# A change to a kernel

A Trainium2 kernel in raw Bass. Each change is traced through the code before it is run; then its result is given, and at the end why.

## The inputs

From the reference program:

~~~python
kernel_name = 'mk_dlrm_tower_d1_rec_r8_31a26a'
~~~

The reference program's inputs, by name, type and shape:

~~~text
r_dense: float32 [2048, 128]
ids: int32 [2048, 26]
tbl_0: float32 [12500, 128]
tbl_1: float32 [12500, 128]
tbl_2: float32 [1000, 128]
tbl_3: float32 [1250, 128]
tbl_4: float32 [12500, 128]
tbl_5: float32 [12500, 128]
tbl_6: float32 [1000, 128]
tbl_7: float32 [1000, 128]
tbl_8: float32 [1250, 128]
tbl_9: float32 [12500, 128]
tbl_10: float32 [1000, 128]
tbl_11: float32 [125000, 128]
tbl_12: float32 [12500, 128]
tbl_13: float32 [12500, 128]
tbl_14: float32 [1250, 128]
tbl_15: float32 [12500, 128]
tbl_16: float32 [1000, 128]
tbl_17: float32 [12500, 128]
tbl_18: float32 [1250, 128]
tbl_19: float32 [1000, 128]
tbl_20: float32 [1000, 128]
tbl_21: float32 [1000, 128]
tbl_22: float32 [1000, 128]
tbl_23: float32 [1000, 128]
tbl_24: float32 [1000, 128]
tbl_25: float32 [1000, 128]
W_top1: float32 [479, 512]
b_top1: float32 [512]
W_top2: float32 [512, 256]
b_top2: float32 [256]
W_top3: float32 [256, 1]
~~~

## The kernel

This version passes the check below. Parts that the changes do not touch are left out, as marked.

~~~python
from contextlib import ExitStack
import concourse.bass as bass
from concourse import mybir
F32 = mybir.dt.float32
F32R = mybir.dt.float32r
F16 = mybir.dt.float16
I32 = mybir.dt.int32
U32 = mybir.dt.uint32
ALU = mybir.AluOpType
ACT = mybir.ActivationFunctionType
P = 128
ONEHOT = 10
RING = 4
MAX_ROUND = 4
BLOCKS = 4
def plan(table_rows):
    nt = len(table_rows)
    least = min(table_rows)
    small = [f for f in range(nt) if table_rows[f] == least]
    first = ONEHOT - 7
    onehot = sorted(small[-7:] + small[:first])
    runs = []
# ... lines 23 to 31 left out
    def triu(n, m):
        return n * nv - n * (n + 1) // 2 + m - n - 1
# ... lines 34 to 44 left out
def dlrm_tower(nc, r_dense, ids, tables, W1, b1, W2, b2, W3, out):
    B, NT = ids.shape
    D = r_dense.shape[1]
    F1, F2 = W1.shape[1], W2.shape[1]
    NV = NT + 1
    HALF = (NV - 1) // 2
    PAIRS = NV * HALF
    TILES = B // P
    UNITS = TILES // 2
    END = UNITS - 1
    Q = 2 * P
    NJ, NI = 4, P // 4
    F1C, F2C = F1 // P, F2 // P
    PC = -(-PAIRS // P)
    MC = NV // PC
    KP = MC * HALF
    K = ONEHOT
    FIRST = ((1, 0), (3, 2), (5, 4), (6, 7), (8,), (9,))
    SECOND = ((0,), (2,), (6, 7), (4,), (8, 9), (1,), (3,), (5,))
    LOW = (0, 1, 2, 3, 4)
    HIGH = (8, 9, 5, 6, 7)
    LAST = ((0, 1), (2, 3), (4,))
    PARKED = {0: 0, 1: 1, 2: 2, 3: 3, 4: 4, 8: 5, 9: 6, 5: 2, 6: 3, 7: 4}
    PLACES = 5
    WHOLE = (1, 3, 5)
    LEADING = (0, 1, 2, 3, 4, 6, 5, 7, 8, 9)
    IDS_PLACE = 7
    onehot, rounds = plan([t.shape[0] for t in tables])
    NR = len(rounds)
# ... lines 74 to 76 left out
    V = tables[onehot[0]].shape[0]
    CH = 8
    VP = V // CH
# ... lines 80 to 83 left out
    STORED = 16 * NJ
    SHUFFLED = 16 * (PC + 1)
    WEIGHTS = 16 * (len(w1_pieces) + 5)
    dots = nc.dram_tensor("dots", (2, NV, NV, Q), F32, kind="Internal").ap()
    dots_last = nc.dram_tensor("dots_last", (2, NV, NV, P), F32, kind="Internal").ap()
    ids_rows = nc.dram_tensor("ids_rows", (K, B), F16, kind="Internal").ap()
    with ExitStack() as ctx:
        def sb(name, shape, dt):
            return ctx.enter_context(nc.sbuf_tensor(name, shape, dt))
        def psum(name, shape, dt):
            return ctx.enter_context(nc.psum_tensor(name, shape, dt))
        def sem(name):
            return ctx.enter_context(nc.semaphore(name))
        T = sb("T", [P, 3, P, NV], F32)
# ... lines 98 to 122 left out
        def table_at(region, first):
            return region[:, first:first + CH * D].rearrange("p (c d) -> p c d", c=CH)
# ... lines 125 to 131 left out
        gram_ps = psum("gram_ps", [P, 2, 512], F32)
# ... lines 133 to 151 left out
        numbers_ready = sem("numbers_ready")
# ... lines 153 to 162 left out
        hot_ready = sem("hot_ready")
        hot_looked = sem("hot_looked")
        turned = sem("turned")
        look_free = sem("look_free")
        dense_ready = sem("dense_ready")
        steps_ready = sem("steps_ready")
        gram_done = sem("gram_done")
        gram_free = sem("gram_free")
        l1_done = sem("l1_done")
# ... lines 172 to 177 left out
        def second(u):
            return 1 + u % 2
        def T_tile(u, l):
            return T[:, l * second(u)]
        def T_unit(u):
            return T[:, 0:second(u) + 1:second(u)]
        def looks(u):
            if u < 2:
                return (FIRST, SECOND)[u]
            return LAST if u == END else tuple((k,) for k in (HIGH, LOW)[u % 2])
        def wide(u, k):
            return 0 < u < END and (u > 1 or k in LOW)
        def hands(u):
            return [(k, h) for g in looks(u) for k in g for h in range(2 if wide(u, k) else 1)]
        def hands_before(u):
            return sum(len(hands(v)) for v in range(u))
        def by_steps(u, at):
            return u >= 3 and at not in (3, 9)
        def look_count(u, k):
            return hands_before(u) + max(i for i, (kk, _) in enumerate(hands(u)) if kk == k) + 1
        def in_unit(u):
            return [k for g in looks(u) for k in g]
        def ids_place(u, k):
            i = in_unit(u).index(k)
            if u == 1 and i < PLACES:
                return i, 1, max(look_count(0, 2 * i), look_count(0, 2 * i + 1))
            if u <= 2:
                return i % PLACES, u + 1 if u == 2 else 2, look_count(1, in_unit(1)[i + (PLACES if u == 2 else -PLACES)])
            return i, u + 1, look_count(u - 1, in_unit(u - 1)[i])
        splits = [k for k in in_unit(0) if k not in WHOLE] + list(WHOLE)
        def hi_count(k):
            return LEADING.index(k) + 1
        def lo_count(k):
            return splits.index(k) + 1
        def cycle(u):
            if u == 0:
                return [("turn", 0, 1, 0), ("turn", 0, 1, 1), ("look", 1, 0), ("turn", 0, 1, 2), ("look", 1, 1),
                        ("turn", 0, 1, 3), ("turn", 0, 1, 4), ("look", 1, 2), ("look", 1, 3),
                        ("turn", 1, 0, 0), ("look", 1, 4), ("turn", 1, 0, 1), ("turn", 1, 0, 2), ("look", 1, 5),
                        ("turn", 1, 0, 3), ("look", 1, 6), ("turn", 1, 0, 4), ("look", 1, 7)]
            return ([("turn", u, 1, 0), ("look", u + 1, 0), ("look", u + 1, 1), ("turn", u, 1, 1),
                     ("turn", u, 1, 2), ("look", u + 1, 2), ("turn", u, 1, 3), ("turn", u, 1, 4)]
                    + [("look", u + 1, g) for g in range(3, len(looks(u + 1)))]
                    + [("turn", u + 1, 0, r) for r in range(NR)])
        START = [("look", 0, 0), ("look", 0, 1), ("turn", 0, 0, 0), ("look", 0, 2), ("turn", 0, 0, 1),
                 ("look", 0, 3), ("turn", 0, 0, 2), ("look", 0, 4), ("turn", 0, 0, 3), ("turn", 0, 0, 4),
                 ("look", 0, 5)]
        order = list(START)
        for u in range(END):
            order += cycle(u)
        order += [("turn", END, 1, r) for r in range(NR)]
        use_of = {key: i for i, key in enumerate(order)}
        assert NR == 5 and K == 10 and len(use_of) == len(order) == sum(len(looks(u)) + 2 * NR for u in range(UNITS))
        assert all(sorted(HIGH)[i] == LOW[-1] + 1 + i for i in range(PLACES))
        def bank_of(key):
            return use_of[key] % RING
        def spread_bank(j):
            return [mlp_ps[:, 1].rearrange("p f q -> p (f q)"), gram_ps[:, 0], gram_ps[:, 1],
                    mlp_ps[:, 0].rearrange("p f q -> p (f q)"), look_ps[:, 3]][j]
        def ids_bank(g):
            return [mlp_ps[:, 1].rearrange("p f q -> p (f q)"), gram_ps[:, 0], gram_ps[:, 1],
                    mlp_ps[:, 0].rearrange("p f q -> p (f q)")][g]
        def l1_order(u):
            return (2, 3, 0, 1) if u == END - 1 else (0, 1, 2, 3)
        def last_l1(l, f):
            if l == 0:
                return look_ps[:, f // 2, f % 2 * P:(f % 2 + 1) * P]
            return [mlp_ps[:, 0, 0], mlp_ps[:, 1, 0], gram_ps[:, 0], gram_ps[:, 1]][f][:, 0:P]
        def last_l2(l):
            return look_ps[:, 2 + l, 0:F2]
        def dots_store(rows_dram, j, first, end):
            at = 64 * (j // 2) + NV * (j % 2)
            return (rows_dram.rearrange("m n (j i) -> m n j i", j=NJ)[:, :, j],
                    gram[at:at + NV, j % 2, :, first:end])
        def pairs_load(rows_dram, c, dst):
            samples, step = rows_dram.shape[2], NV + 1
            count = min(MC, NV - 1 - MC * c)
            src = rows_dram.rearrange("m n s -> (m n s)")[(MC * c * step + 1) * samples:
                                                          ((MC * c + count) * step + 1) * samples]
            src = src.rearrange("(m x) -> m x", m=count)[:, 0:HALF * samples]
            return dst[0:count * HALF], src.rearrange("m (k s) -> m k s", k=HALF)
        def far_load(rows_dram, dst):
            first, step = (NV - HALF) * NV, NV + 1
            return (dst[KP - HALF:KP],
                    rows_dram.rearrange("m n s -> (m n) s")[first:first + (HALF - 1) * step + 1:step])
        def pieces(u, l):
            ends = [9, 18, 27, NI] if u == END and l == 1 else [6, 14, 23, NI]
            return list(zip([0] + ends, ends))
        def last_pairs(l, c):
            return pairs[0:KP, END % 2, c, l * P:(l + 1) * P]
        block = ctx.enter_context(nc.Block())
        @block.sync
        def _(sp):
            def load_raw(k):
                if k not in WHOLE and in_turn.index(k) >= len(raw_slots):
                    sp.wait_ge(lo_ready, in_turn.index(k) - len(raw_slots) + 1)
                src = tables[onehot[k]].rearrange("(p c) d -> p c d", c=CH)
                sp.dma_start(raw[k][0:VP16], src[0:VP16]).then_inc(raw_landed[k], 16)
                sp.dma_start(raw[k][VP16:VP], src[VP16:VP]).then_inc(raw_landed[k], 16)
            def load_dense(u, l):
                t = 2 * u + l
                if u > 0:
                    sp.wait_ge(turned, NR * (t - 1))
                sp.dma_start(rows[:, l, place[0], :], dense_v[:, t, :]).then_inc(dense_landed[l], 16)
            def load_ids_near(u, first, end):
                for k in in_unit(u)[first:end]:
                    place, _, used = ids_place(u, k)
                    cols = 2 * Q if wide(u, k) else Q
                    sp.wait_ge(hot_ready, used)
                    sp.dma_start(ids_near[:, place, 0:cols], ids_rows[k:k + 1, u * Q:u * Q + cols]
                                 .to_broadcast([P, cols])).then_inc(ids_near_landed[place], 16)
            def load_pair_weights(c):
                for w_row, cnt, chunk, r, step in w1_pieces:
                    if chunk == c:
                        sp.dma_start(w1[r:r + step * (cnt - 1) + 1:step, c, :], W1[w_row:w_row + cnt, :]
                                     ).then_inc(weights_landed, 16)
            def load_small_weights():
                sp.dma_start(w1[:, PC, :], W1[PAIRS:PAIRS + D, :]).then_inc(weights_landed, 16)
                with nc.allow_non_contiguous_dma(reason="a few hundred words"):
                    sp.dma_start(bias1[:], b1.rearrange("(c p) -> p c", p=P)).then_inc(weights_landed, 16)
                sp.dma_start(w3[:], W3.rearrange("f o -> o f").to_broadcast([P, F2])).then_inc(weights_landed, 16)
                sp.dma_start(bias2[:], b2.rearrange("(o f) -> o f", o=1).to_broadcast([P, F2])).then_inc(weights_landed, 16)
            def shuffle(u):
                if u >= 2:
                    sp.wait_ge(shuffled[u % 2], SHUFFLED * (u // 2))
                sp.wait_ge(gram_free, 2 * BLOCKS * (u + 1))
                for j in range(NJ):
                    sp.dma_start(*dots_store(dots[u % 2], j, 0, 2 * NI)).then_inc(dots_stored, 16)
                if u + 2 < UNITS:
                    load_ids_near(u + 2, *((0, 2) if u == 0 else (4, 5)))
                if u >= 2:
                    sp.wait_ge(l1_done, 2 * (u - 1))
                sp.wait_ge(dots_stored, STORED * (u + 1))
                for c in range(PC):
                    sp.dma_start(*pairs_load(dots[u % 2], c, pairs[0:KP, u % 2, c])).then_inc(shuffled[u % 2], 16)
                sp.dma_start(*far_load(dots[u % 2], pairs[0:KP, u % 2, PC - 1])).then_inc(shuffled[u % 2], 16)
            def shuffle_last(l, groups, chunks):
                sp.wait_ge(gram_free, BLOCKS * (2 * END + l + 1))
                for j in groups:
                    sp.dma_start(*dots_store(dots_last[l], j, l * NI, (l + 1) * NI)).then_inc(dots_last_stored[l], 16)
                if l == 0:
                    sp.wait_ge(l1_done, 2 * (END - 1))
                sp.wait_ge(dots_last_stored[l], STORED)
                for c in chunks:
                    sp.dma_start(*pairs_load(dots_last[l], c, last_pairs(l, c))).then_inc(shuffled_last[l][c], 16)
                if l == 0:
                    sp.dma_start(*far_load(dots_last[l], last_pairs(l, PC - 1))).then_inc(shuffled_last[l][PC - 1], 16)
# ... lines 325 to 363 left out
        @block.gpsimd
        def _(pool):
            nc.gpsimd.memset(ident[:], 0.0).then_inc(ident_zero, 1)
            pool.wait_ge(ident_zero, 1)
            nc.gpsimd.affine_select(out=ident[:], in_=ident[:], compare_op=ALU.not_equal, fill=1.0, base=0,
                                    pattern=[[-1, P]], channel_multiplier=1).then_inc(ident_ready, 1)
            nc.gpsimd.iota(minus_row[:], pattern=[[0, 1]], base=0, channel_multiplier=-CH,
                           allow_small_or_imprecise_dtypes=True).then_inc(minus_row_ready, 1)
            nc.gpsimd.iota(numbers[:], pattern=[[1, CH]], base=0, channel_multiplier=CH,
                           allow_small_or_imprecise_dtypes=True).then_inc(numbers_ready, 1)
            def progress(u):
                def looked(hand):
                    return hot_looked, hands_before(u + 1) + min(hand, len(hands(u + 1)))
                t = 2 * u
                return [(gram_done, BLOCKS * t + 1), (gram_done, BLOCKS * t + 2), looked(1), looked(2),
                        (gram_done, BLOCKS * t + 3), (gram_done, BLOCKS * t + 4), looked(3), looked(4),
                        (turned, NR * (t + 1) + 2), (l1_done, 2 * u - 1), (turned, NR * (t + 1) + 3),
                        looked(5), looked(6), (turned, NR * (t + 1) + 5), (l1_done, 2 * u),
                        (gram_done, BLOCKS * t + 5), (gram_done, BLOCKS * t + 6), looked(7), looked(8),
                        (gram_done, BLOCKS * t + 7), (gram_done, BLOCKS * t + 8), looked(9), looked(10),
                        (turned, NR * (t + 2) + 3), (turned, NR * (t + 2) + 5)]
            def keep_pace(t, r):
                u, l = t // 2 - 1, t % 2
                if t == 0:
                    if r == 4:
                        pool.wait_ge(hot_looked, 2)
                elif t == 1:
                    pool.wait_ge(hot_looked, (2, 4, 6, 8, 9)[r])
                elif t == 2:
                    if r == 1:
                        pool.wait_ge(gram_done, 3)
                    else:
                        pool.wait_ge(hot_looked, (10, 0, 12, 14, 16)[r])
                elif t == 3:
                    if r == 1:
                        pool.wait_ge(gram_done, 6)
                    else:
                        pool.wait_ge(hot_looked, (17, 0, 19, 21, 22)[r])
                else:
                    step = (5, 8, 10, 13, 16, 17, 20, 23, 26, 28)[NR * l + r] - (6, 5, 4, 2, 1, 0)[u - 1]
                    steps_u = progress(u) + (progress(u + 1) if u + 1 < END else [])
                    pool.wait_ge(*steps_u[max(0, min(step, len(steps_u) - 1))])
            def gather(t):
                if t == 0:
                    pool.wait_ge(ids_first_landed, 16)
                if t == 1:
                    pool.wait_ge(ids_landed, 16)
                index = ids_first if t == 0 else ids_all[:, t]
                for r in range(NR):
                    if t >= 2:
                        pool.wait_ge(turned, NR * (t - 2) + r + 1)
                    if t == 1 and r == 2:
                        pool.wait_ge(ids_rows_stored, 16)
                    for i, n in enumerate(rounds[r]):
                        if n == 0:
                            continue
                        if i == (1 if r < NR - 1 else 2):
                            keep_pace(t, r)
                        pool.indirect_dma_start(
                            rows[:, t % 2, place[n], :], None, tables[n - 1],
                            bass.IndirectOffsetOnAxis(ap=index[:, n - 1:n].bitcast(U32), axis=0),
                        ).then_inc(rows_landed[t % 2][r], 16)
# ... lines 426 to 428 left out
        def _(dve):
            def split(k):
                dve.wait_ge(hi_ready, hi_count(k))
                if k in WHOLE:
                    dve.wait_ge(hot_looked, look_count(0, k))
                for c in range(0, CH, 2):
                    minus = nc.vector.tensor_tensor(tab_lo[:VP, k, c:c + 2], raw[k][:VP, c:c + 2],
                                                    tab_hi[:VP, k, c:c + 2].bitcast(F32), ALU.subtract)
                minus.then_inc(lo_ready, 1)
            def compare(u, at):
                k, h = hands(u)[at]
                count = hands_before(u) + at
                slot = count % 2
                if u == 0:
                    dve.wait_ge(ids_relative, k // 2 * 2 + 2)
                else:
                    place, loads, _ = ids_place(u, k)
                    dve.wait_ge(ids_near_landed[place], 16 * loads)
                if count >= 2:
                    dve.wait_ge(hot_looked, count - 1)
                elif count == 1:
                    dve.wait_ge(zeros_used, 1)
                if u == 1 and at == 0:
                    dve.wait_ge(numbers_ready, 1)
                if u == 3 and at == 0:
                    dve.wait_ge(steps_ready, 1)
                first, cols = (4 * h, 2 * Q) if wide(u, k) else (0, Q)
                parts = CH * Q // cols
                rows_hot = hot[:VP, slot].rearrange("p c q -> p (c q)").rearrange("p (c q) -> p c q", q=cols)
                if u == 0:
                    near = ids_near[:VP, k // 2, k % 2 * Q:(k % 2 + 1) * Q]
                    for c in range(CH):
                        eq = nc.vector.tensor_scalar(rows_hot[:, c], near, float(c), None, ALU.is_equal)
                elif by_steps(u, at):
                    near = ids_near[:VP, place, 0:cols].rearrange("p (c q) -> p c q", c=1).to_broadcast([VP, parts, cols])
                    eq = nc.vector.tensor_tensor(rows_hot, near, steps[:VP, first:first + parts].rearrange(
                        "p (c q) -> p c q", q=1).to_broadcast([VP, parts, cols]), ALU.is_equal)
                else:
                    for c in range(parts):
                        eq = nc.vector.tensor_scalar(rows_hot[:, c], ids_near[:VP, place, 0:cols],
                                                     numbers[:VP, first + c:first + c + 1], None, ALU.is_equal)
                eq.then_inc(hot_ready, 1)
            def dense_out(u, l):
                if u >= 2:
                    dve.wait_ge(l1_done, 2 * (u - 1))
                dve.wait_ge(look_free, use_of["turn", u, l, dense_round] + 1)
                if u == END:
                    dst = dense[:, u % 2, l * P:(l + 1) * P].rearrange("p (g s i) -> p g s i", g=2, s=2)
                else:
                    dst = dense[:, u % 2].rearrange("p (g s l i) -> p l g s i", g=2, s=2, l=2)[:, l]
                nc.vector.tensor_copy(dst, T_tile(u, l)[:, :, 0].rearrange("p (g i s) -> p g s i", g=2, s=2)
                                      ).then_inc(dense_ready, 1)
            def gram_out(u, l, parts=range(BLOCKS)):
                if u == 0 and l == 0:
                    dve.wait_ge(lo_ready, len(in_turn))
                if u > 0 and l == 0 and 0 in parts:
                    dve.wait_ge(dots_stored, STORED * u)
                for b in parts:
                    first, end = pieces(u, l)[b]
                    dve.wait_ge(gram_done, BLOCKS * (2 * u + l) + b + 1)
                    nc.vector.tensor_copy(gram[:, :, :, l * NI + first:l * NI + end],
                                          gram_ps[:, b % 2, 0:2 * (end - first) * NV]
                                          .rearrange("p (i s n) -> p s n i", s=2, n=NV)).then_inc(gram_free, 1)
            def y_out(u):
                if u == 0:
                    dve.wait_ge(weights_landed, WEIGHTS)
                dve.wait_ge(l2_done, u + 1)
                sums = mlp_ps[:, 0]
                nc.vector.tensor_tensor(sums, sums, bias2[:].rearrange("p (l f) -> p l f", l=1).to_broadcast([P, 2, F2]),
                                        ALU.add).then_inc(biased, 1)
                dve.wait_ge(biased, u + 1)
                for l in range(2):
                    nc.vector.scalar_tensor_tensor(sums[:, l], sums[:, l], 0.0, w3[:], ALU.max, ALU.mult,
                                                   accum_out=y[:, 2 * u + l:2 * u + l + 1]).then_inc(y_ready, 1)
            def last_y_out(l):
                dve.wait_ge(l2_done, UNITS + l)
                if l == 0:
                    nc.vector.tensor_tensor(last_l2(l), last_l2(l), bias2[:], ALU.add).then_inc(biased, 1)
                    dve.wait_ge(biased, UNITS)
                nc.vector.scalar_tensor_tensor(last_l2(l), last_l2(l), 0.0, w3[:], ALU.max, ALU.mult,
                                               accum_out=y[:, 2 * END + l:2 * END + l + 1]).then_inc(y_ready, 1)
            nc.vector.memset(ids_hot[:, K * TILES:], 0.0).then_inc(ids_hot_ready, 1)
            nc.vector.memset(hot[:VP, 1, 0:2].bitcast(F32), 0.0).then_inc(zeros_ready, 1)
            dve.wait_ge(ident_ready, 1)
            nc.vector.tensor_copy(ident_half, ident[0:K, 0:K].rearrange("p (k o) -> p k o", o=1).to_broadcast([K, K, P])
                                  ).then_inc(ident_half_ready, 1)
            dve.wait_ge(ids_landed, 16)
            ids_hot_v = ids_hot[:, 0:K * TILES].rearrange("p (t k) -> p t k", k=K)
            nc.vector.tensor_copy(ids_hot_v[:, :, 0:1], ids_all[:, :, onehot[0]:onehot[0] + 1]).then_inc(ids_hot_ready, 1)
# ... lines 518 to 529 left out
            for at in range(6, K):
                if at > 6:
                    split(in_unit(0)[at])
                compare(0, at)
            dve.wait_ge(ids_t_ready, UNITS)
            dve.wait_ge(numbers_ready, 1)
            nc.vector.tensor_copy(steps, numbers[:]).then_inc(steps_ready, 1)
            compare(1, 0)
            dense_out(0, 0)
            gram_out(0, 0, (0, 1))
            compare(1, 1)
            gram_out(0, 0, (2, 3))
            split(WHOLE[0])
            for at in range(2, 9):
                compare(1, at)
            dense_out(0, 1)
            gram_out(0, 1, (0, 1))
            compare(1, 9)
            gram_out(0, 1, (2, 3))
            split(WHOLE[1])
            compare(1, 10)
            split(WHOLE[2])
            for at in range(11, 15):
                compare(1, at)
            compare(2, 0)
            dense_out(1, 0)
            compare(2, 1)
            for u in range(1, END):
                gram_out(u, 0, (0, 1))
                compare(u + 1, 2)
                compare(u + 1, 3)
                gram_out(u, 0, (2, 3))
                for at in range(4, min(8, len(hands(u + 1)))):
                    compare(u + 1, at)
                dense_out(u, 1)
                if u + 1 < END:
                    gram_out(u, 1, (0, 1))
                    compare(u + 1, 8)
                    compare(u + 1, 9)
                    gram_out(u, 1, (2, 3))
                    compare(u + 2, 0)
                    compare(u + 2, 1)
                else:
                    gram_out(u, 1)
                dense_out(u + 1, 0)
                y_out(u - 1)
            gram_out(END, 0)
            dense_out(END, 1)
            gram_out(END, 1)
            y_out(END - 1)
            last_y_out(0)
            last_y_out(1)
        @block.scalar
        def _(act):
            def hi_out(k):
                act.wait_ge(raw_landed[k], 32)
                nc.scalar.copy(tab_hi[:VP, k], raw[k][:VP]).then_inc(hi_ready, 1)
            def spread_out(j):
                act.wait_ge(ids_spread, j + 1)
                nc.scalar.activation(ids_near[:VP, j], spread_bank(j)[:VP], ACT.Identity, bias=minus_row[:VP]
                                     ).then_inc(ids_relative, 2)
            def look_out(u, g):
                if g == 0 and u > 0:
                    act.wait_ge(gram_done, BLOCKS * (2 * u - 1))
                ks = sorted(looks(u)[g])
                act.wait_ge(hot_looked, max(look_count(u, k) for k in ks))
                n0 = onehot[ks[0]] + 1
                src = look_ps[:, bank_of(("look", u, g))]
                if len(ks) == 1:
                    now = nc.scalar.copy(T_unit(u)[:, :, :, n0], src[:, 0:Q].rearrange("p (l q) -> p l q", l=2))
                    if wide(u, ks[0]):
                        if u > 1 and g >= 2:
                            act.wait_ge(unparked, u - 1)
                        now = nc.scalar.copy(park[:, PARKED[ks[0]]], src[:, Q:2 * Q])
                else:
                    n1 = onehot[ks[1]] + 1
                    now = nc.scalar.copy(T_unit(u)[:, :, :, n0:n1 + 1:n1 - n0].rearrange("p l q n -> p n l q"),
                                         src.rearrange("p (n l q) -> p n l q", n=2, l=2))
                now.then_inc(look_free, 1)
            def unpark(u):
                act.wait_ge(look_free, use_of["look", u - 1, len(looks(u - 1)) - 1] + 1)
                sets = [(5, 6, 7, 8, 9)] if u % 2 else [(0,), (1, 2), (3, 4)]
                for ks in sets:
                    n, at, cnt = onehot[ks[0]] + 1, PARKED[ks[0]], len(ks)
                    now = nc.scalar.copy(T_unit(u)[:, :, :, n:n + cnt].rearrange("p l q n -> p n l q"),
                                         park[:, at:at + cnt].rearrange("p n (l q) -> p n l q", l=2))
                now.then_inc(unparked, 1)
            def turn_out(u, l, r):
                n, cnt = rounds[r][0], len(rounds[r])
                act.wait_ge(turned, NR * (2 * u + l) + r + 1)
                if r == dense_round and u > 0:
                    act.wait_ge(dense_ready, 2 * u - 1 + l)
                nc.scalar.copy(T_tile(u, l)[:, :, n:n + cnt].rearrange("p q n -> p n q"),
                               look_ps[:, bank_of(("turn", u, l, r)), 0:cnt * P].rearrange("p (n q) -> p n q", n=cnt)
                               ).then_inc(look_free, 1)
            def h1_out(u, half):
                if u == 0 and half == 0:
                    act.wait_ge(weights_landed, WEIGHTS)
                act.wait_ge(l1_done, 2 * u + half + 1)
                if u > 0 and half == 0:
                    act.wait_ge(l2_done, u)
                for f in l1_order(u)[half * F1C // 2:(half + 1) * F1C // 2]:
                    by_sample = h1[:, f].rearrange("p (l g i s) -> p g s l i", l=2, g=2, s=2)
                    by_pair = mlp_ps[:, f // 2, f % 2].rearrange("p (g s l i) -> p g s l i", g=2, s=2, l=2)
                    for g in range(2):
                        relu = nc.scalar.activation(by_sample[:, g], by_pair[:, g], ACT.Relu, bias=bias1[:, f:f + 1])
                    relu.then_inc(h1_ready, 1)
            def last_h1_out(l):
                for step in range(F1C if l else F1C // 2):
                    act.wait_ge(l1_done, 2 * END + 2 * l + step + 1)
                    for f in ([step] if l else [2 * step, 2 * step + 1]):
                        nc.scalar.activation(h1[:, f, l * P:(l + 1) * P].rearrange("p (g i s) -> p g s i", g=2, s=2),
                                             last_l1(l, f).rearrange("p (g s i) -> p g s i", g=2, s=2),
                                             ACT.Relu, bias=bias1[:, f:f + 1]).then_inc(h1_ready, 1)
            def last_store(groups):
                act.wait_ge(gram_free, BLOCKS * TILES)
                for j in groups:
                    act.dma_start(*dots_store(dots_last[1], j, NI, 2 * NI)).then_inc(dots_last_stored[1], 16)
            def last_load(chunks):
                act.wait_ge(dots_last_stored[1], STORED)
                for c in chunks:
                    act.dma_start(*pairs_load(dots_last[1], c, last_pairs(1, c))).then_inc(shuffled_last[1][c], 16)
                act.dma_start(*far_load(dots_last[1], last_pairs(1, PC - 1))).then_inc(shuffled_last[1][PC - 1], 16)
# ... lines 653 to 678 left out
            turn_out(0, 0, 4)
            look_out(0, 5)
            turn_out(0, 1, 0)
            turn_out(0, 1, 1)
            look_out(1, 0)
            turn_out(0, 1, 2)
            look_out(1, 1)
            turn_out(0, 1, 3)
            turn_out(0, 1, 4)
            look_out(1, 2)
            look_out(1, 3)
            turn_out(1, 0, 0)
            look_out(1, 4)
            turn_out(1, 0, 1)
            turn_out(1, 0, 2)
            look_out(1, 5)
            turn_out(1, 0, 3)
            look_out(1, 6)
            turn_out(1, 0, 4)
            look_out(1, 7)
            for u in range(1, END):
                turn_out(u, 1, 0)
                look_out(u + 1, 0)
                look_out(u + 1, 1)
                turn_out(u, 1, 1)
                unpark(u + 1)
                if u > 1:
                    h1_out(u - 1, 0)
                turn_out(u, 1, 2)
                look_out(u + 1, 2)
                if u == 1:
                    h1_out(u - 1, 0)
                turn_out(u, 1, 3)
                turn_out(u, 1, 4)
                h1_out(u - 1, 1)
                for g in range(3, len(looks(u + 1))):
                    look_out(u + 1, g)
                for r in range(NR):
                    turn_out(u + 1, 0, r)
            turn_out(END, 1, 0)
            turn_out(END, 1, 1)
            h1_out(END - 1, 0)
            turn_out(END, 1, 2)
            turn_out(END, 1, 3)
            turn_out(END, 1, 4)
            h1_out(END - 1, 1)
            last_store(range(NJ // 2, NJ))
            last_h1_out(0)
            last_load(range(1, PC, 2))
            last_h1_out(1)
        @block.tensor
        def _(pe):
            def take_bank(key):
                if use_of[key] >= RING:
                    pe.wait_ge(look_free, use_of[key] - RING + 1)
                return bank_of(key)
            def look(u, g):
                bank = take_bank(("look", u, g))
                for k in looks(u)[g]:
                    at, count = sorted(looks(u)[g]).index(k), look_count(u, k)
                    if u == 0 and k in WHOLE:
                        dst = look_ps[:, bank, at * Q:(at + 1) * Q]
                        pe.wait_ge(hot_ready, count)
                        pe.wait_ge(raw_landed[k], 32)
                        for c in range(CH):
                            mm = pe.matmul(dst, raw[k][:VP, c], hot[:VP, (count - 1) % 2, c].bitcast(F32),
                                           start=(c == 0), stop=(c == CH - 1))
                        mm.then_inc(hot_looked, 1)
                        continue
                    if u <= 1:
                        pe.wait_ge(hi_ready, hi_count(k))
                        pe.wait_ge(lo_ready, lo_count(k))
                    halves, cols = (2, 2 * Q) if wide(u, k) else (1, Q)
                    dst = look_ps[:, bank, at * Q:at * Q + cols]
                    for h in range(halves):
                        hand = count - halves + h
                        pe.wait_ge(hot_ready, hand + 1)
                        rows_hot = hot[:VP, hand % 2].rearrange("p c q -> p (c q)").rearrange("p (c q) -> p c q", q=cols)
                        parts = CH // halves
                        for i in range(parts):
                            c = h * parts + i
                            for half, w in enumerate((tab_hi, tab_lo)):
                                mm = pe.matmul(dst, w[:VP, k, c], rows_hot[:, i],
                                               start=(c == 0 and half == 0), stop=(c == CH - 1 and half == 1))
                        mm.then_inc(hot_looked, 1)
            def turn(u, l, r):
                if r == dense_round:
                    pe.wait_ge(dense_landed[l], 16 * (u + 1))
                pe.wait_ge(rows_landed[l][r], 16 * (len(rounds[r]) - (r == dense_round)) * (u + 1))
                bank = take_bank(("turn", u, l, r))
                for i, n in enumerate(rounds[r]):
                    mm = pe.transpose(look_ps[:, bank, i * P:(i + 1) * P], rows[:, l, place[n], :], ident[:])
                mm.then_inc(turned, 1)
            def products(u, l, b):
                t = 2 * u + l
                if b == 0:
                    pe.wait_ge(look_free, use_of["turn", u, l, NR - 1] + 1)
                    if l == 0:
                        pe.wait_ge(look_free, use_of["look", u, len(looks(u)) - 1] + 1)
                        if u > 1:
                            pe.wait_ge(unparked, u - 1)
                if BLOCKS * t + b >= 2:
                    pe.wait_ge(gram_free, BLOCKS * t + b - 1)
                if t == 0 and b == 0:
                    pe.wait_ge(steps_ready, 1)
                if b % 2 == 1 and 1 < u < END:
                    pe.wait_ge(hot_ready, hands_before(u + 1) + min(2 if l == 0 else 8, len(hands(u + 1)) - 1)
                               + (b == 3 and (l == 0 or u + 1 < END)))
                src = T_tile(u, l).rearrange("p (g i s) n -> p g i (s n)", g=2, s=2)
                first, end = pieces(u, l)[b]
                for i in range(first, end):
                    for g in range(2):
                        at = (i - first) * 2 * NV
                        mm = pe.matmul(gram_ps[64 * g:64 * g + 2 * NV, b % 2, at:at + 2 * NV], src[:, g, i],
                                       src[:, g, i], start=True, stop=True)
                mm.then_inc(gram_done, 1)
            def layer1(u, first, end):
                for i in range(first, end):
                    f, c = l1_order(u)[i // (PC + 1)], i % (PC + 1)
                    if i == 0:
                        if u == 0:
                            pe.wait_ge(weights_landed, WEIGHTS)
                        pe.wait_ge(shuffled[u % 2], SHUFFLED * (u // 2 + 1))
                        pe.wait_ge(dense_ready, 2 * u + 2)
                    if u > 0 and c == 0 and f == 0:
                        pe.wait_ge(y_ready, 2 * u)
                    if u > 0 and c == 0 and f == 2:
                        pe.wait_ge(h1_ready, F1C * u)
                    kk = P if c == PC else KP
                    rhs = dense[:, u % 2] if c == PC else pairs[:kk, u % 2, c]
                    mm = pe.matmul(mlp_ps[:, f * 2 // F1C, f % 2], w1[:kk, c, f * P:(f + 1) * P], rhs,
                                   start=(c == 0), stop=(c == PC))
                    if c == PC and f % 2 == 1:
                        mm.then_inc(l1_done, 1)
            def layer2(u, tiles=range(2)):
                pe.wait_ge(h1_ready, F1C * (u + 1))
                for l in tiles:
                    for c in range(F1C):
                        mm = pe.matmul(mlp_ps[:, 0, l], h1[:, c, l * P:(l + 1) * P], w2[:, c],
                                       start=(c == 0), stop=(c == F1C - 1))
                if l == 1:
                    mm.then_inc(l2_done, 1)
            def last_layer1(l):
                def product(f, c, first):
                    if c == PC:
                        rhs, kk = dense[:, END % 2, l * P:(l + 1) * P], P
                    else:
                        pe.wait_ge(shuffled_last[l][c], 32 if c == PC - 1 else 16)
                        rhs, kk = pairs[:KP, END % 2, c, l * P:(l + 1) * P], KP
                    return pe.matmul(last_l1(l, f), w1[:kk, c, f * P:(f + 1) * P], rhs,
                                     start=(c == first), stop=(c == PC - 1))
                pe.wait_ge(dense_ready, 2 * END + l + 1)
                if l == 0:
                    for f in range(F1C):
                        for c in (PC, *range(PC)):
                            mm = product(f, c, PC)
                        if f % 2 == 1:
                            mm.then_inc(l1_done, 1)
                    return
                for f in range(F1C):
                    product(f, PC, PC)
                for c in range(PC):
                    for f in range(F1C):
                        mm = product(f, c, PC)
                        if c == PC - 1:
                            mm.then_inc(l1_done, 1)
            def last_layer2(l):
                for c in range(F1C):
                    pe.wait_ge(h1_ready, F1C * (END + l) + c + 1)
                    mm = pe.matmul(last_l2(l), h1[:, c, l * P:(l + 1) * P], w2[:, c],
                                   start=(c == 0 and l == 0), stop=(c == F1C - 1))
                mm.then_inc(l2_done, 1)
            def idle_products(n, wide):
                zeros = hot[:VP, 1, 0:wide].rearrange("p c q -> p (c q)")
                for _ in range(n):
                    mm = pe.matmul(look_ps[:, 2, 0:wide * Q], hot[:VP, 1, 0, 0:P], zeros, start=True, stop=True)
                return mm
            def turn_ids(t, dst):
                return pe.transpose(dst, ids_hot[:, t * K:t * K + P], ident[:])
# ... lines 858 to 901 left out
            look(1, 3)
            for b in range(BLOCKS):
                products(0, 1, b)
            turn(1, 0, 0)
            look(1, 4)
            turn(1, 0, 1)
            turn(1, 0, 2)
            look(1, 5)
            turn(1, 0, 3)
            look(1, 6)
            turn(1, 0, 4)
            look(1, 7)
            for u in range(1, END):
                turn(u, 1, 0)
                products(u, 0, 0)
                products(u, 0, 1)
                look(u + 1, 0)
                products(u, 0, 2)
                products(u, 0, 3)
                look(u + 1, 1)
                turn(u, 1, 1)
                if u > 1:
                    layer1(u - 1, 0, 8)
                turn(u, 1, 2)
                look(u + 1, 2)
                layer1(u - 1, 8 if u > 1 else 0, 12)
                turn(u, 1, 3)
                turn(u, 1, 4)
                layer1(u - 1, 12, 16)
                if u + 1 < END:
                    products(u, 1, 0)
                    products(u, 1, 1)
                    look(u + 1, 3)
                    products(u, 1, 2)
                    products(u, 1, 3)
                    look(u + 1, 4)
                else:
                    for b in range(BLOCKS):
                        products(u, 1, b)
                for r in range(3):
                    turn(u + 1, 0, r)
                layer2(u - 1, [0])
                for r in range(3, NR):
                    turn(u + 1, 0, r)
                layer2(u - 1, [1])
            turn(END, 1, 0)
            for b in range(BLOCKS):
                products(END, 0, b)
            turn(END, 1, 1)
            layer1(END - 1, 0, 8)
            turn(END, 1, 2)
            layer1(END - 1, 8, 12)
            turn(END, 1, 3)
            turn(END, 1, 4)
            layer1(END - 1, 12, 16)
            for b in range(BLOCKS):
                products(END, 1, b)
            layer2(END - 1)
            last_layer1(0)
            last_layer2(0)
            pe.wait_ge(y_ready, 2 * (UNITS - 1))
            pe.wait_ge(gram_free, BLOCKS * TILES)
            pe.matmul(last_l2(1), ident[:], bias2[:], start=True, stop=False)
            last_layer1(1)
            last_layer2(1)
_INS = ['r_dense', 'ids'] + [f'tbl_{i}' for i in range(26)] + ['W_top1', 'b_top1', 'W_top2', 'b_top2', 'W_top3']
def kernel(**inputs):
    import numpy as _np
    import concourse.bacc as _bacc
    from concourse import mybir as _mybir
# ... lines 972 to 974 left out
    for name in _INS:
        a = _np.ascontiguousarray(inputs[name])
        arrays[f"in_{name}_dram"] = a
        args.append(nc.dram_tensor(f"in_{name}_dram", a.shape, _mybir.dt.from_np(a.dtype), kind="ExternalInput").ap())
    out = nc.dram_tensor("out_0_dram", (inputs['r_dense'].shape[0], 1), _mybir.dt.float32, kind="ExternalOutput").ap()
# ... lines 980 to 983 left out
~~~

## The check

Each version is built for the chip and then run in the instruction-level simulator with its race detector on. The run must end, and the outputs must be finite and agree with the reference within bounds. A version can fail by a data race, a semaphore race, a deadlock, NaN or inf, wrong values, a read of memory that it has not written, or a refusal by the build. The simulator fills memory that was never written with NaN and refuses most reads of bytes that still belong to an earlier tile. The race detector takes semaphore waits and drains, with what follows from them, as order. Queue order serves between TensorE's matmuls and transposes, except in the row-tile case below; on another engine it does not order a compute instruction's write after an earlier compute instruction's read, whatever the distance. It also counts as data races, when nothing orders them, two engines on one PSUM bank and 32-partition quadrant, reads included; two matmuls from different row tiles of one tiling mode into one bank and quadrant; and two Pool instructions in which different Q7 cores both read or both write the same 16 partitions, the cores being counted from each operand's start partition. A wait on an engine's compute instruction covers its earlier compute instructions. Most reads of SBUF or PSUM bytes last written under another tensor's name are refused, padding included.

## Change 1, to the kernel above

~~~diff
--- before.py
+++ after.py
@@ -192,7 +192,7 @@
         def hands_before(u):
             return sum(len(hands(v)) for v in range(u))
         def by_steps(u, at):
-            return u >= 3 and at not in (3, 9)
+            return u == 1 or u >= 2 and at not in (3, 9)
         def look_count(u, k):
             return hands_before(u) + max(i for i, (kk, _) in enumerate(hands(u)) if kk == k) + 1
         def in_unit(u):
@@ -215,10 +215,12 @@
                         ("turn", 0, 1, 3), ("turn", 0, 1, 4), ("look", 1, 2), ("look", 1, 3),
                         ("turn", 1, 0, 0), ("look", 1, 4), ("turn", 1, 0, 1), ("turn", 1, 0, 2), ("look", 1, 5),
                         ("turn", 1, 0, 3), ("look", 1, 6), ("turn", 1, 0, 4), ("look", 1, 7)]
+            if u == END - 1:
+                return ([("turn", u, 1, r) for r in range(NR)] + [("look", u + 1, g) for g in range(len(LAST))]
+                        + [("turn", u + 1, 0, r) for r in range(NR)])
             return ([("turn", u, 1, 0), ("look", u + 1, 0), ("look", u + 1, 1), ("turn", u, 1, 1),
-                     ("turn", u, 1, 2), ("look", u + 1, 2), ("turn", u, 1, 3), ("turn", u, 1, 4)]
-                    + [("look", u + 1, g) for g in range(3, len(looks(u + 1)))]
-                    + [("turn", u + 1, 0, r) for r in range(NR)])
+                     ("turn", u, 1, 2), ("look", u + 1, 2), ("turn", u, 1, 3), ("turn", u, 1, 4),
+                     ("look", u + 1, 3), ("look", u + 1, 4)] + [("turn", u + 1, 0, r) for r in range(NR)])
         START = [("look", 0, 0), ("look", 0, 1), ("turn", 0, 0, 0), ("look", 0, 2), ("turn", 0, 0, 1),
                  ("look", 0, 3), ("turn", 0, 0, 2), ("look", 0, 4), ("turn", 0, 0, 3), ("turn", 0, 0, 4),
                  ("look", 0, 5)]
@@ -373,15 +375,20 @@
                            allow_small_or_imprecise_dtypes=True).then_inc(numbers_ready, 1)
             def progress(u):
                 def looked(hand):
-                    return hot_looked, hands_before(u + 1) + min(hand, len(hands(u + 1)))
+                    return hot_looked, hands_before(u + 1) + hand
                 t = 2 * u
-                return [(gram_done, BLOCKS * t + 1), (gram_done, BLOCKS * t + 2), looked(1), looked(2),
-                        (gram_done, BLOCKS * t + 3), (gram_done, BLOCKS * t + 4), looked(3), looked(4),
-                        (turned, NR * (t + 1) + 2), (l1_done, 2 * u - 1), (turned, NR * (t + 1) + 3),
-                        looked(5), looked(6), (turned, NR * (t + 1) + 5), (l1_done, 2 * u),
-                        (gram_done, BLOCKS * t + 5), (gram_done, BLOCKS * t + 6), looked(7), looked(8),
-                        (gram_done, BLOCKS * t + 7), (gram_done, BLOCKS * t + 8), looked(9), looked(10),
-                        (turned, NR * (t + 2) + 3), (turned, NR * (t + 2) + 5)]
+                early = [(gram_done, BLOCKS * t + b + 1) for b in range(BLOCKS)]
+                late = [(gram_done, BLOCKS * (t + 1) + b + 1) for b in range(BLOCKS)]
+                layer = [(l1_done, 2 * u - 1), (l1_done, 2 * u)]
+                last_turns = [(turned, NR * (t + 2) + 3), (turned, NR * (t + 2) + 5)]
+                if u == 0:
+                    return [looked(13), looked(14), looked(15)]
+                if u == END - 1:
+                    return [*early, (turned, NR * (t + 2)), looked(1), looked(2), *late, looked(3), looked(4), layer[0],
+                            looked(5), layer[1], *last_turns]
+                return [*early[:2], looked(1), looked(2), *early[2:], looked(3), looked(4), (turned, NR * (t + 1) + 2),
+                        layer[0], (turned, NR * (t + 1) + 3), looked(5), looked(6), (turned, NR * (t + 1) + 5), layer[1],
+                        *late[:2], looked(7), looked(8), *late[2:], looked(9), looked(10), *last_turns]
             def keep_pace(t, r):
                 u, l = t // 2 - 1, t % 2
                 if t == 0:
@@ -393,16 +400,13 @@
                     if r == 1:
                         pool.wait_ge(gram_done, 3)
                     else:
-                        pool.wait_ge(hot_looked, (10, 0, 12, 14, 16)[r])
+                        pool.wait_ge(hot_looked, (10, 0, 11, 13, 14)[r])
                 elif t == 3:
-                    if r == 1:
-                        pool.wait_ge(gram_done, 6)
-                    else:
-                        pool.wait_ge(hot_looked, (17, 0, 19, 21, 22)[r])
+                    pool.wait_ge(hot_looked, (15, 16, 18, 19, 20)[r])
                 else:
-                    step = (5, 8, 10, 13, 16, 17, 20, 23, 26, 28)[NR * l + r] - (6, 5, 4, 2, 1, 0)[u - 1]
-                    steps_u = progress(u) + (progress(u + 1) if u + 1 < END else [])
-                    pool.wait_ge(*steps_u[max(0, min(step, len(steps_u) - 1))])
+                    step = ((-2, 1, 5, 10, 12, 12, 14, 16, 17, 17) if u == END - 1 else
+                            (-2, 0, 3, 6, 8, 10, 12, 16, 19, 21))[NR * l + r]
+                    pool.wait_ge(*(progress(u)[step] if step >= 0 else progress(u - 1)[step]))
             def gather(t):
                 if t == 0:
                     pool.wait_ge(ids_first_landed, 16)
@@ -449,8 +453,6 @@
                 elif count == 1:
                     dve.wait_ge(zeros_used, 1)
                 if u == 1 and at == 0:
-                    dve.wait_ge(numbers_ready, 1)
-                if u == 3 and at == 0:
                     dve.wait_ge(steps_ready, 1)
                 first, cols = (4 * h, 2 * Q) if wide(u, k) else (0, Q)
                 parts = CH * Q // cols
@@ -554,29 +556,34 @@
             compare(2, 0)
             dense_out(1, 0)
             compare(2, 1)
-            for u in range(1, END):
+            for u in range(1, END - 1):
                 gram_out(u, 0, (0, 1))
                 compare(u + 1, 2)
                 compare(u + 1, 3)
                 gram_out(u, 0, (2, 3))
-                for at in range(4, min(8, len(hands(u + 1)))):
+                for at in range(4, 8):
                     compare(u + 1, at)
                 dense_out(u, 1)
-                if u + 1 < END:
-                    gram_out(u, 1, (0, 1))
-                    compare(u + 1, 8)
-                    compare(u + 1, 9)
-                    gram_out(u, 1, (2, 3))
-                    compare(u + 2, 0)
-                    compare(u + 2, 1)
-                else:
-                    gram_out(u, 1)
+                gram_out(u, 1, (0, 1))
+                compare(u + 1, 8)
+                compare(u + 1, 9)
+                gram_out(u, 1, (2, 3))
+                compare(u + 2, 0)
+                compare(u + 2, 1)
                 dense_out(u + 1, 0)
                 y_out(u - 1)
+            gram_out(END - 1, 0)
+            compare(END, 2)
+            dense_out(END - 1, 1)
+            compare(END, 3)
+            gram_out(END - 1, 1)
+            compare(END, 4)
+            dense_out(END, 0)
+            y_out(END - 2)
             gram_out(END, 0)
+            y_out(END - 1)
             dense_out(END, 1)
             gram_out(END, 1)
-            y_out(END - 1)
             last_y_out(0)
             last_y_out(1)
         @block.scalar
@@ -696,7 +703,7 @@
             look_out(1, 6)
             turn_out(1, 0, 4)
             look_out(1, 7)
-            for u in range(1, END):
+            for u in range(1, END - 1):
                 turn_out(u, 1, 0)
                 look_out(u + 1, 0)
                 look_out(u + 1, 1)
@@ -711,17 +718,27 @@
                 turn_out(u, 1, 3)
                 turn_out(u, 1, 4)
                 h1_out(u - 1, 1)
-                for g in range(3, len(looks(u + 1))):
-                    look_out(u + 1, g)
+                look_out(u + 1, 3)
+                look_out(u + 1, 4)
                 for r in range(NR):
                     turn_out(u + 1, 0, r)
+            for r in range(NR):
+                turn_out(END - 1, 1, r)
+            look_out(END, 0)
+            unpark(END)
+            look_out(END, 1)
+            h1_out(END - 2, 0)
+            look_out(END, 2)
+            h1_out(END - 2, 1)
+            for r in range(NR):
+                turn_out(END, 0, r)
             turn_out(END, 1, 0)
             turn_out(END, 1, 1)
             h1_out(END - 1, 0)
             turn_out(END, 1, 2)
+            h1_out(END - 1, 1)
             turn_out(END, 1, 3)
             turn_out(END, 1, 4)
-            h1_out(END - 1, 1)
             last_store(range(NJ // 2, NJ))
             last_h1_out(0)
             last_load(range(1, PC, 2))
@@ -781,7 +798,7 @@
                     pe.wait_ge(gram_free, BLOCKS * t + b - 1)
                 if t == 0 and b == 0:
                     pe.wait_ge(steps_ready, 1)
-                if b % 2 == 1 and 1 < u < END:
+                if b % 2 == 1 and 1 < u < END - 1:
                     pe.wait_ge(hot_ready, hands_before(u + 1) + min(2 if l == 0 else 8, len(hands(u + 1)) - 1)
                                + (b == 3 and (l == 0 or u + 1 < END)))
                 src = T_tile(u, l).rearrange("p (g i s) n -> p g i (s n)", g=2, s=2)
@@ -911,7 +928,7 @@
             look(1, 6)
             turn(1, 0, 4)
             look(1, 7)
-            for u in range(1, END):
+            for u in range(1, END - 1):
                 turn(u, 1, 0)
                 products(u, 0, 0)
                 products(u, 0, 1)
@@ -928,35 +945,48 @@
                 turn(u, 1, 3)
                 turn(u, 1, 4)
                 layer1(u - 1, 12, 16)
-                if u + 1 < END:
-                    products(u, 1, 0)
-                    products(u, 1, 1)
-                    look(u + 1, 3)
-                    products(u, 1, 2)
-                    products(u, 1, 3)
-                    look(u + 1, 4)
-                else:
-                    for b in range(BLOCKS):
-                        products(u, 1, b)
+                products(u, 1, 0)
+                products(u, 1, 1)
+                look(u + 1, 3)
+                products(u, 1, 2)
+                products(u, 1, 3)
+                look(u + 1, 4)
                 for r in range(3):
                     turn(u + 1, 0, r)
                 layer2(u - 1, [0])
                 for r in range(3, NR):
                     turn(u + 1, 0, r)
                 layer2(u - 1, [1])
+            turn(END - 1, 1, 0)
+            for b in range(BLOCKS):
+                products(END - 1, 0, b)
+            for r in range(1, NR):
+                turn(END - 1, 1, r)
+            look(END, 0)
+            for b in range(BLOCKS):
+                products(END - 1, 1, b)
+            look(END, 1)
+            layer1(END - 2, 0, 8)
+            look(END, 2)
+            layer1(END - 2, 8, 16)
+            for r in range(3):
+                turn(END, 0, r)
+            layer2(END - 2, [0])
+            for r in range(3, NR):
+                turn(END, 0, r)
+            layer2(END - 2, [1])
             turn(END, 1, 0)
             for b in range(BLOCKS):
                 products(END, 0, b)
             turn(END, 1, 1)
             layer1(END - 1, 0, 8)
             turn(END, 1, 2)
-            layer1(END - 1, 8, 12)
+            layer1(END - 1, 8, 16)
             turn(END, 1, 3)
+            layer2(END - 1)
             turn(END, 1, 4)
-            layer1(END - 1, 12, 16)
             for b in range(BLOCKS):
                 products(END, 1, b)
-            layer2(END - 1)
             last_layer1(0)
             last_layer2(0)
             pe.wait_ge(y_ready, 2 * (UNITS - 1))
~~~

### Trace

1. Hunks, in order.
- `by_steps`: unit 1, and unit 2 outside positions 3 and 9, now use the `steps` form; touches `hot`, `ids_near`, `steps`.
- `cycle(END-1)`: new order of turns and looks; touches `use_of`, the `look_ps` ring banks and every `look_free` count behind them.
- `progress` and `keep_pace`: new Pool pacing on `hot_looked`, `gram_done`, `turned`.
- `compare`: the `numbers_ready` wait is removed, and the `steps_ready` wait moves from unit 3 to unit 1.
- DVE tail: `compare(END, 2..4)`, `dense_out`, `y_out(END-1)` are moved.
- ACT tail: unit END-1 is unrolled; `h1_out` is moved.
- `products`: the `hot_ready` gate is dropped for u = END-1.
- PE tail: unit END-1 is unrolled; `layer1` and `layer2` are moved.

2. Sizes. The old tuple `(6, 5, 4, 2, 1, 0)[u - 1]` has six entries for u = 1..UNITS-2, consistent with UNITS = 8, END = 7, TILES = 16. NV = 27, HALF = 13, PC = 3; the 16 layer-1 steps give F1C = 4. Hands: unit 0 has 10, unit 1 has 15, units 2..6 have 10, unit 7 has 5. `hands_before`: 10, 25, 35, 45, 55, 65, 75 for units 1..7.

3. Is `steps` written before `compare(1, 0)` reads it? DVE issues `dve.wait_ge(numbers_ready, 1)`, then `tensor_copy(steps, numbers[:]).then_inc(steps_ready, 1)`, then `compare(1, 0)`, which waits on `steps_ready` 1. The same-engine read after write therefore has a semaphore, which the Trainium skill's VectorE page requires. The removed `numbers_ready` wait is covered by the one before the copy, also for positions 3 and 9 that still read `numbers`.

4. Are the operands legal? Wide: first = 4h, cols = 512, parts = 4. Narrow, such as k = 6 in unit 1: first = 0, cols = 256, parts = 8, so `steps[:VP, 0:8]` of CH = 8. Unit 7 already ran this narrow form and units 3..6 the wide one. The ids of unit 1 are absolute and were compared with `numbers`, whose copy is `steps`. The declaration of `steps` is left out, but it is written at the same point and was kept through unit 7 before. Same values.

5. Ring order. New `order` for cycle(6): turns (6,1,0..4), looks (7,0..2), turns (7,0,0..4). PE issues turn(6,1,0), products(6,0), turns (6,1,1..4), look(7,0), products(6,1), look(7,1), layer1, look(7,2), layer1, turns (7,0,*). ACT issues turn_out(6,1,0..4), look_out(7,0), unpark, look_out(7,1), look_out(7,2), turn_out(7,0,*). Both sequences match. Each cycle(6) still has 13 entries, so the length assertion holds. In earlier cycles `range(3, 5)` equals the two looks now written out.

6. Does ACT overwrite T too early? Unit 6 uses T[0], T[1]; unit 7 uses T[0], T[2]. look_out(7,0) waits `gram_done` 4·13 = 52, all of products(6,0) and everything before, including (5,1), the last reader of T[2]. unpark(7) and turn_out(7,0) follow on ACT. turn_out(7,0) of the dense round waits `dense_ready` 13, which is dense_out(6,0). turn_out(7,1) waits 14, dense_out(6,1). turn_out(6,1) writes T[1], last read by products(4,1) and dense_out(4,1), both covered. unpark(7) is the sixth increment; products(7,0,0) asks `unparked` 6.

7. Hot slots and a possible cycle around unit 7. compare(7,0), (7,1) give `hot_ready` 76, 77 before gram_out(6,0). compare(7,2) needs `hot_looked` 76 and compare(7,3) needs 77, both from look(7,0), which PE issues before products(6,1). DVE may therefore wait there before gram_out(6,1). dense_out(6,1) needs `l1_done` 10, i.e. layer1(4), done in the loop. compare(7,4) needs 78, from look(7,1), which needs hands 78 and 79, i.e. compare(7,2), (7,3). look(7,2) then needs 80. No cycle. The dropped `hot_ready` gate concerned `gram_ps` products, which read no `hot`.

8. MLP of unit 5. layer1(5): f = 0 waits `y_ready` 10 (y_out(4), before gram_out(6,0)); f = 2 waits `h1_ready` 20 (h1_out(4)). h1_out(5,0) waits `l1_done` 11, given by steps 0..7 ahead of look(7,2); it reads mlp bank 0 while PE later writes bank 1. h1_out(5,1) waits 12, given before turn(7,0,0). layer2(5,[0]) waits 24; ACT reaches it without needing turns (7,0). dense_out(7,0) waits 12 before overwriting the dense half read by layer1(5). y_out(5) waits `l2_done` 6.

9. MLP of unit 6. Order (2,3,0,1): f = 2 waits `h1_ready` 24, f = 0 waits `y_ready` 12. h1_out(6,0) reads bank 1 after `l1_done` 13 while f = 0, 1 go into bank 0. h1_out(6,1) waits 14 and does not need turn(7,1,3). layer2(6) waits `h1_ready` 28, so bank 0 is free of ACT. y_out(6) waits `l2_done` 7 and stands after gram_out(7,0); nothing that leads to layer2(6) needs dense_out(7,1) or gram_out(7,1). PE takes bank 0 again for tile 1 only after `y_ready` 14. last_h1_out(0) overwrites h1 after `l1_done` 15, whose matmul is behind layer2(6) in PE order.

10. Can Pool pacing block a turn?
- t = 2: 10, gram 3, 11, 13, 14, while PE has 18 looked hands before turn(1,0,0).
- t = 3: up to 20 of 25 before turn(1,1,0).
- t = 4: `progress(0)[-2]` is 10+14 = 24, then gram 9, looked 27, 28, `turned` 17.
- t = 5: `turned` 18, looked 31, gram 14, 15, looked 34, all ahead of turn(2,1,0).
- Units 3..6 first wait for `turned` 10u+3, with `keep_pace`'s u = t // 2 - 1, i.e. turn(u,0,2), rows already gathered.
- t = 14: `turned` 63, gram 50, looked 76, gram 56, looked 79, all before turn(7,0,0).
- t = 15: looked 79, 80, `turned` 73, 75, 75, all before turn(7,1,0).

The largest index is 21 of 25, and 17 of 18 for u = 6. Reuse of `rows` still has its own `turned` wait.

11. SP order of calls is left out and unchanged. Its printed waits for late units include `turned` 65/70, `gram_free` 48/56/60/64, `l1_done` 10/12 and `hot_ready` up to 75. The consumers moved later, and shuffle_last(0), which wants `l1_done` 12, serves only last_layer1. gram_out(7,0) still waits `dots_stored` 448. The unit-5 gate values (67, 68, 73, 74) are also unchanged.

12. Weighing. No open fault remains. The riskiest access is look_out/unpark(7) writing T[0] next to unit 6's products, closed by `act.wait_ge(gram_done, BLOCKS * (2 * u - 1))`. The riskiest new order is y_out(6) before dense_out(7,1), closed by ACT's h1_out(6,1) coming before turn_out(7,1,3). The forecast is a pass; the residual doubt lies in the unprinted SP sequence.

Verdict before the run: it passes the check (chance of passing: 88 in 100).

### Result

The version failed with a data race.

~~~text
PsumBankConflict: PSUM bank conflict (core 0): PE WRITE(gram_ps) and the earlier DVE READ(gram_ps) both use PSUM bank 5, partitions 0-31, and nothing orders them: the earlier instruction is DVE instruction #116 and engine PE is only synchronized with DVE instructions through #115.
Prior Instruction I-1427 : DVE TensorTensor wait:S[steps_ready]>=1 out=[dt.float32r@hot_set:[[4096, 125], [1, 2048]]] in=[dt.float16@ids_near_set:[[2560, 125], [0, 4], [1, 512]], dt.float32@gram_ps_set+1012:[[1024, 125], [1, 4], [0, 512]]] op=AluOpType.is_equal  update:S[hot_ready]++1
Current Instruction I-2636 :  PE Matmult out=[dt.float32@gram_ps_set+512:[[1024, 54], [1, 54]]] in=[dt.float32@T_set+324:[[10368, 128], [1, 54]], dt.float32@T_set+324:[[10368, 128], [1, 54]]] start_tensor_calc=True stop_tensor_calc=True tile_size=(128, 64) tile_position=(0, 0) 
~~~

## Trying a fix

The message gives `steps` an address: the DVE compare's second input is `gram_ps_set+1012`, bank 5. Its wait on `steps_ready` makes it `compare(1, 0)`. The PE write starts at `gram_ps+512` from `T_set+324`, sample 12, so it is the first matmul of `products(0, 0, 1)`; PE has only `steps_ready`, DVE #115. The new `by_steps` admits unit 1, and unit 2, while the gate on odd blocks still skips u = 0 and 1. The change also removed it for u = END - 1, where unit 7 still reads `steps`. A repair can make every odd block wait for the last preceding `steps` compare: hands 1, 2, 9, 10 for u = 0; 2, 3, 8, 9 for the loop; 2, 2, 3, 3 for END - 1. The gate itself serves all; moving `steps` needs left-out lines.

~~~diff
--- before.py
+++ after.py
@@ -799,7 +799,12 @@
                 if t == 0 and b == 0:
                     pe.wait_ge(steps_ready, 1)
-                if b % 2 == 1 and 1 < u < END - 1:
-                    pe.wait_ge(hot_ready, hands_before(u + 1) + min(2 if l == 0 else 8, len(hands(u + 1)) - 1)
-                               + (b == 3 and (l == 0 or u + 1 < END)))
+                if b % 2 == 1 and u < END:
+                    if u == 0:
+                        hand = (1, 9)[l] + (b == 3)
+                    elif u == END - 1:
+                        hand = (2, 3)[l]
+                    else:
+                        hand = (2, 8)[l] + (b == 3)
+                    pe.wait_ge(hot_ready, hands_before(u + 1) + hand)
                 src = T_tile(u, l).rearrange("p (g i s) n -> p g i (s n)", g=2, s=2)
                 first, end = pieces(u, l)[b]
~~~

The counts become 11, 12, 19, 20; then 27, 28, 33, 34; and 77, 78 for unit 6. Each named compare stands before the `gram_out` of its block and needs only looks that PE issued earlier: `hot_looked` 9, 10, 17, 18, 25, 26, 31, 32, 75, 76. Later compares follow `gram_done` waits, and `look(END, 2)` waits for 80 before the products of END. The new risk is a deadlock through left-out SP loads or another fault hidden behind this one. Chance of passing: 85 in 100.

The patched version passed the check.

The run confirms the gate, on the simulator only; the patched version was not run on a chip. No run tested the u = 0, u = 1 and END - 1 counts separately. The patch cures the fault and keeps `steps` in units 1 and 2, giving up overlap of PE with the awaited compares. At END - 1, the waits at b = 3 repeat those at b = 1. Sending `at` 0, 1, 8 and 9 of unit 1 to `numbers` in `by_steps` could replace the u = 0 waits.

## Why change 1 failed

The products reach only 9·54 = 486 words and `steps` starts at word 500, so no bytes overlap. The rule, in the check's text and the Trainium skill's PSUM page, goes by bank and quadrant: two such accesses at the same time raise `PSUM_COLLISION`, status 1004, and the colliding reads mostly return wrong data. Before the change, units 1 and 2 read `numbers`, and the gate covered u = 2 to END - 1. A chip is exposed whenever the compare and the matmul overlap in time (not run).

The trace in hindsight. Step 7 went wrong: "The dropped `hot_ready` gate concerned `gram_ps` products, which read no `hot`." The products indeed read no `hot`, but it does not follow that the gate could go; the step never asked why the gate existed. `b % 2` is exactly the bank index in `gram_ps[..., b % 2, ...]`, so the gate guards the second bank alone, and `products` also waits on `steps_ready` although it reads no `steps`. In `at not in (3, 9)`, each position is the second compare issued between two block pairs, the one that the gate's count does not cover (positions 2 and 8 are covered). Together these point to `steps` sharing that bank.

Step 4 checked the shape of `steps` but not its memory, and treated the unprinted declaration as harmless. Step 3 checked only the write before the read, not the read against later PE writes. Step 12's "No open fault remains" is therefore false, and its riskiest access was the wrong one.

By the same rule the failing version has further unordered pairs, which the message does not name and the patched version orders. Examples are `compare(1, 8)` against `products(0, 1, 1)`, `compare(2, 0)` and `compare(2, 1)` against `products(1, 0, 1)`, `compare(2, 8)` against `products(1, 1, 3)`, `compare(7, 0)` and `compare(7, 1)` against `products(6, 0, 1)`, and `compare(7, 2)` against `products(6, 1, 1)`. Whether `compare(1, 1)` and `products(0, 0, 3)` are another such pair depends on where the left-out PE lines put `look(1, 0)`. The counts that step 10 gives for t = 2 to 5, 14 and 15 hold.

To carry over. When a change widens the use of an operand or drops a wait whose reason is not evident, find which memory the operand is in. In PSUM, each access, read or write, must be ordered against every other engine's access to that bank and quadrant, even at disjoint columns.
